# A change to a kernel

A Trainium2 kernel in raw Bass. Each change is traced through the code before it is run; then its result is given, and at the end why.

## The inputs

From the reference program:

~~~python
kernel_name = 'mk_gnn_resnorm_d1_gnn_r8_9e3543'
~~~

The reference program's inputs, by name, type and shape:

~~~text
x: float32 [384, 1024]
src: int32 [6144]
dst: int32 [6144]
edge_type_5: int32 [6144]
L0_gnn_edge_type_weights: float32 [4]
L0_gnn_wq: float32 [1024, 1024]
L0_gnn_bq: float32 [1024]
L0_gnn_wk: float32 [1024, 1024]
L0_gnn_bk: float32 [1024]
L0_gnn_wv: float32 [1024, 1024]
L0_gnn_bv: float32 [1024]
L0_gnn_wiq: float32 [1024, 1024]
L0_gnn_biq: float32 [1024]
L0_gnn_wik: float32 [1024, 1024]
L0_gnn_bik: float32 [1024]
L0_gnn_wiv: float32 [1024, 1024]
L0_gnn_biv: float32 [1024]
L0_gnn_wo: float32 [1024, 1024]
L0_gnn_bo: float32 [1024]
~~~

## The kernel

This version passes the check below. Parts that the changes do not touch are left out, as marked.

~~~python
from contextlib import ExitStack
import concourse.bass as bass
import numpy as np
from concourse import mybir
F32 = mybir.dt.float32
F32R = mybir.dt.float32r
BF16 = mybir.dt.bfloat16
FP16 = mybir.dt.float16
I32 = mybir.dt.int32
ACT = mybir.ActivationFunctionType
ALU = mybir.AluOpType
AX_X = mybir.AxisListType.X
ds = bass.ds
P = 128
N = 384
NT = N // P
F = 1024
KT = F // P
HEADS = 16
D = F // HEADS
PAIRS = HEADS // 2
HALF = 512
ETYPES = 4
LN_EPS = 1e-5
E = 6144
CHUNKS = E // P
GC = 8
GROUPS = CHUNKS // GC
GE = GC * P
PACK = 8
DH = N // PACK
RING = 4
L1_TILES = 3 * KT
IV_TILE = L1_TILES
PAIR_TILE = IV_TILE + KT
WO_TILE = PAIR_TILE + 2 * PAIRS
TILES = WO_TILE + KT
LAST_TILES = TILES - RING
SCORE_PLACES = (1, 3, 4)
LEAD = 2
POOL_COLS = 896
FIRST_COLS = 448
WARM_UP = 22
HALVES = (slice(0, HALF), slice(HALF, F))
V2_PIECES = [[(2 * n + h, HALVES[h]) for h in range(2)] for n in range(NT)]
OUT_PIECES = [[(6, HALVES[0]), (7, HALVES[1])], [(0, HALVES[0]), (1, HALVES[1])],
              [(3, HALVES[0]), (4, slice(HALF, F - HALF // 2)), (2, slice(F - HALF // 2, F))]]
NEG = -3.0e38
SCALE = 1.0 / 8.0
BITS = slice(0, DH)
CODES = slice(DH, 2 * DH)
def gnn_layer(nc, x_t, x_rows, weights, bias_cols, bias_rows, edge_weights, edge_cols, edge_rows,
              key_rows, src_rows, out):
    with ExitStack() as ctx:
        def sb(name, shape, dt):
            return ctx.enter_context(nc.sbuf_tensor(name, shape, dt))
        def sem(name):
            return ctx.enter_context(nc.semaphore(name))
        x_hi, x_lo = sb("x_hi", [P, KT, N], F32R), sb("x_lo", [P, KT, N], F32R)
        att_hi, att_lo = x_hi, x_lo
# ... lines 61 to 63 left out
        pt_hi, pt_lo = h_hi[:, V0 + 4:V0 + 7, :], h_lo[:, V0 + 4:V0 + 7, :]
        w_raw = sb("w_raw", [P, RING, F], F32)
        w_hi, w_lo = sb("w_hi", [P, RING, F], F32R), sb("w_lo", [P, RING, F], F32R)
        v2 = sb("v2", [P, NT, F], F32)
        vp_hi, vp_lo = sb("vp_hi", [P, 2, NT, 3 * D], F32R), sb("vp_lo", [P, 2, NT, 3 * D], F32R)
        probs = sb("probs", [P, 2 * NT, N], F32)
        mask = sb("mask", [P, NT, N], F32)
        ident = sb("ident", [P, P], F32)
        res = sb("res", [P, NT, F], F32)
        row = sb("row", [P, F], F32)
# ... lines 74 to 76 left out
        mean_var = sb("mean_var", [P, NT, 2], F32)
        std = sb("std", [P, NT], F32)
        rstd, shift = sb("rstd", [P, NT], F32), sb("shift", [P, NT], F32)
        v2_flat = v2[:, :, :].rearrange("p a b -> p (a b)")
        h_hi_flat, h_lo_flat = (h[:, :, :].rearrange("p b n -> p (b n)") for h in (h_hi, h_lo))
        def w_part(t, s, cols):
            if isinstance(t, int) and t >= LAST_TILES:
                place = slice((t - LAST_TILES) * F + cols.start, (t - LAST_TILES) * F + cols.stop)
                return h_hi_flat[:, place], h_lo_flat[:, place]
            return w_hi[:, s, cols], w_lo[:, s, cols]
        def x_raw(s):
            return v2_flat[:, 2 * N * s:2 * N * (s + 1)].rearrange("p (k n) -> p k n", k=2)
# ... lines 89 to 107 left out
        iota_i = sb("iota_i", [P, N], I32)
# ... lines 109 to 112 left out
        mov = sb("mov", [P, GC, 2 * DH], BF16)
# ... lines 114 to 120 left out
        tab_i = sb("tab_i", [P, NT, DH], I32)
        ident4 = sb("ident4", [P, P], F32)
        diag = picked.rearrange("p c d -> p (c d)").rearrange("p (t n) -> p t n", t=NT)
        field = probs[:, 0:NT, :].bitcast(I32).rearrange("p t (d r) -> p t d r", r=PACK)
        pick1 = probs[:, 0:NT, :]
        codes = probs[:, NT:2 * NT, :]
        bank = [ctx.enter_context(nc.psum_tensor(f"bank{i}", [P, HALF], F32)) for i in range(8)]
        acc = bank[6:8]
        score_bank = [bank[i] for i in (0, 1, 2, 3, 4, 0)]
        pt_bank = [bank[i] for i in (3, 4, 2)]
        gather_ps = bank[5][:, 0:GC * DH].rearrange("p (c d) -> p c d", c=GC)
        scatter_ps, last_scatter_ps = (b[:, 0:NT * 2 * DH].rearrange("p (t d) -> p t d", t=NT)
                                       for b in (bank[4], acc[1]))
        def v_pair(a):
            return v2[:, :, ds(a * P, P)].rearrange("p n (h d) -> p n h d", h=2)
        def v_split(vp, par):
            return vp[:, par, :, :].rearrange("p n (z d) -> p n z d", z=3)[:, :, 0:3:2, :]
        raw_loaded = [sem(f"raw_loaded{s}") for s in range(RING)]
        x_loaded = [sem(f"x_loaded{s}") for s in range(4)]
        small_loaded = sem("small_loaded")
# ... lines 141 to 149 left out
        acc_free = sem("acc_free")
# ... lines 151 to 156 left out
        soft_a, soft_b, soft_pos = sem("soft_a"), sem("soft_b"), sem("soft_pos")
        mask_built = sem("mask_built")
        v2_acc, v2_ready = sem("v2_acc"), sem("v2_ready")
        vp_hi_done, vp_lo_done = sem("vp_hi_done"), sem("vp_lo_done")
        scores_seen = sem("scores_seen")
        scores_ready, masked, exp_done, probs_ready = (
            sem(n) for n in ("scores_ready", "masked", "exp_done", "probs_ready"))
        pt_ready, pt_hi_done, pt_lo_done, pv_done = (
            sem(n) for n in ("pt_ready", "pt_hi_done", "pt_lo_done", "pv_done"))
        att_hi_done, att_lo_done = sem("att_hi_done"), sem("att_lo_done")
        res_ready = sem("res_ready")
        y_ready, var_ready, std_ready, rstd_ready, left_ready, right_ready = (
            sem(n) for n in ("y_ready", "var_ready", "std_ready", "rstd_ready", "left_ready", "right_ready"))
        stored = sem("stored")
        dve_step = sem("dve_step")
        act_step = sem("act_step")
# ... lines 173 to 175 left out
        def _(sp):
            def first_tile(s):
                sp.dma_start(w_raw[:, s, :], weights[s, :, :]).then_inc(raw_loaded[s], 16)
            def load_tile(t, s):
                sp.wait_ge(w_hi_done, t - RING + 1)
                sp.wait_ge(w_lo_dve, t - RING + 1)
                sp.wait_ge(w_lo_pool, t - RING + 1)
                sp.dma_start(w_raw[:, s, :], weights[ds(t, 1), :, :].rearrange("a p n -> (a p) n"))\
                  .then_inc(raw_loaded[s], 16)
            def load_rows(g, slot):
                sp.dma_start(keyb[:, slot, :], key_rows[ds(g, 1), :].to_broadcast([P, GE]))\
                  .then_inc(rows_loaded, 16)
                sp.dma_start(srcb[:, slot, :], src_rows[ds(g, 1), :].to_broadcast([P, GE]))\
                  .then_inc(rows_loaded, 16)
            first_tile(0)
            for p in range(4):
                sp.dma_start(x_raw(p), x_t[:, 2 * p:2 * p + 2, :]).then_inc(x_loaded[p], 16)
            first_tile(1)
            sp.dma_start(bcol[:, :], bias_cols).then_inc(small_loaded, 16)
            sp.dma_start(ew[:, :], edge_weights.to_broadcast([P, ETYPES])).then_inc(small_loaded, 16)
            sp.wait_ge(edge_prep, 1)
            sp.dma_start(key_rows.rearrange("g (c e) -> (g c) e", e=P), er_key[:, :]).then_inc(scratch_stored, 16)
            sp.dma_start(src_rows.rearrange("g (c e) -> (g c) e", e=P), er_src[:, :]).then_inc(scratch_stored, 16)
            first_tile(2)
            sp.wait_ge(scratch_stored, 32)
            load_rows(0, 0)
            first_tile(3)
            sp.dma_start(row[:, :], bias_rows[0:1, :].to_broadcast([P, F])).then_inc(biv_loaded, 16)
            with sp.Fori(1, GROUPS) as g:
                sp.wait_ge(rows_loaded, 32 * g)
                sp.wait_ge(mov_ready, g)
                load_rows(g, ds(g % 2, 1))
                for s in range(RING):
                    load_tile(4 * g + s, s)
            with sp.Fori(GROUPS, TILES // RING) as g:
                for s in range(RING):
                    load_tile(4 * g + s, s)
            for n in range(NT):
                for h, ready in enumerate((left_ready, right_ready)):
                    half = slice(h * HALF, (h + 1) * HALF)
                    sp.wait_ge(ready, n + 1)
                    sp.dma_start(out[n * P:(n + 1) * P, half], res[:, n, half]).then_inc(stored, 16)
            sp.wait_ge(stored, 16 * 2 * NT)
        @block.gpsimd
        def _(pool):
            nc.gpsimd.iota(iota_i[:, :], pattern=[[1, N]], base=0, channel_multiplier=0).then_inc(consts, 1)
            nc.gpsimd.iota(node_i[:, :], pattern=[[P, NT]], base=0, channel_multiplier=1).then_inc(consts, 1)
            nc.gpsimd.memset(later[:, :], 1.0).then_inc(pool_step, 1)
            nc.gpsimd.memset(ident[:, :], 0.0).then_inc(pool_step, 1)
            pool.wait_ge(pool_step, 2)
            nc.gpsimd.affine_select(out=later[:, :], in_=later[:, :], compare_op=ALU.is_gt, fill=0.0, base=0,
                                    pattern=[[1, GE]], channel_multiplier=-1).then_inc(consts, 1)
            nc.gpsimd.affine_select(out=ident[:, :], in_=ident[:, :], compare_op=ALU.not_equal, fill=1.0, base=0,
                                    pattern=[[1, P]], channel_multiplier=-1).then_inc(consts, 1)
            for t in range(LEAD):
                pool.wait_ge(w_hi_done, t + 1)
                nc.gpsimd.tensor_tensor(w_lo[:, t, 0:FIRST_COLS], w_raw[:, t, 0:FIRST_COLS],
                                        w_hi[:, t, 0:FIRST_COLS].bitcast(F32), ALU.subtract).then_inc(w_lo_pool, 1)
            def low_part(t, s):
                pool.wait_ge(w_hi_done, t + 1)
                hi, lo = w_part(t, s, slice(0, POOL_COLS))
                nc.gpsimd.tensor_tensor(lo, w_raw[:, s, 0:POOL_COLS], hi.bitcast(F32), ALU.subtract)\
                    .then_inc(w_lo_pool, 1)
            def v_low(a, par):
                pool.wait_ge(vp_hi_done, a + 1)
                for n in range(NT):
                    ins = nc.gpsimd.tensor_tensor(v_split(vp_lo, par)[:, n, :, :], v_pair(a)[:, n, :, :],
                                                  v_split(vp_hi, par)[:, n, :, :].bitcast(F32), ALU.subtract)
                ins.then_inc(vp_lo_done, 1)
            with pool.Fori(0, (PAIR_TILE - IV_TILE + L1_TILES) // RING) as g:
                for s in range(RING):
                    low_part(RING * g + (s + LEAD), (s + LEAD) % RING)
            def step(j, par):
                t = PAIR_TILE + 2 * j
                s0 = (2 * par + LEAD) % RING
                if not (isinstance(j, int) and j == 0):
                    v_low(j - 1, 1 - par)
                low_part(t + LEAD, s0)
                low_part(t + LEAD + 1, s0 + 1)
            step(0, 0)
            step(1, 1)
            pool.wait_ge(res_loaded, 16)
            pool.wait_ge(bo_loaded, 16)
            for n in range(NT):
                nc.gpsimd.tensor_tensor(res[:, n, :], res[:, n, :], row[:, :], ALU.add).then_inc(res_ready, 1)
            with pool.Fori(1, PAIRS // 2) as jj:
                step(2 * jj, 0)
                step(2 * jj + 1, 1)
            step(PAIRS, 0)
            for t in range(LAST_TILES, TILES):
                low_part(t, t % RING)
        @block.scalar
        def _(act):
            act.dma_start(er[:, :, :], edge_rows).then_inc(edges_loaded, 16)
            act.dma_start(ec[:, :, :], edge_cols).then_inc(edges_loaded, 16)
            act.wait_ge(consts_dve, 1)
            nc.scalar.activation(std[:, 0:1], ident4[:, 0:1], ACT.Copy)
            def high_part(t, s, raws):
                act.wait_ge(raw_loaded[s], 16 * raws)
                nc.scalar.activation(w_part(t, s, slice(0, F))[0], w_raw[:, s, :], ACT.Copy).then_inc(w_hi_done, 1)
            def split(t, s, raws):
                act.wait_ge(tile_done, t - RING + 1)
                high_part(t, s, raws)
            high_part(0, 0, 1)
            for s in range(4):
                act.wait_ge(x_loaded[s], 16)
                nc.scalar.activation(x_hi[:, 2 * s:2 * s + 2, :], x_raw(s), ACT.Copy).then_inc(x_hi_done, 1)
            high_part(1, 1, 1)
            act.wait_ge(small_loaded, 32)
            act.wait_ge(consts_dve, 2)
            def group(g, first=False):
                for s in range(RING):
                    t = RING * g + s
                    high_part(t + LEAD, (s + LEAD) % RING, g + 1 + (s + LEAD) // RING)
                    act.wait_ge(tile_done, t + 1)
                    nc.scalar.activation(h_hi[:, ds(t, 1), :].rearrange("p a n -> p (a n)"), acc[s % 2][:, 0:N],
                                         ACT.Identity, bias=bcol[:, ds(t, 1)]).then_inc(acc_hi, 1)
# ... lines 293 to 302 left out
                    if s == 3:
                        for c in range(2):
                            act.wait_ge(act_step, 2 * g + 2)
                            part = edge_hot[:, GC // 2 * c:GC // 2 * (c + 1), :]
                            ins = nc.scalar.activation(part, part, ACT.Relu, bias=1.0, scale=-1.0)
# ... lines 308 to 311 left out
            nc.scalar.activation(ew_abs[:, :], ew[:, :], ACT.Abs).then_inc(act_step, 1)
            act.wait_ge(act_step, 2 * GROUPS + 1)
            nc.scalar.activation(ew_exp[:, :], ew_abs[:, :], ACT.Exp, scale=-1.0).then_inc(act_step, 1)
            act.wait_ge(act_step, 2 * GROUPS + 2)
            nc.scalar.activation(ew_ln[:, :], ew_exp[:, :], ACT.Ln, bias=1.0).then_inc(soft_a, 1)
            for t in range(IV_TILE, PAIR_TILE):
                split(t + LEAD, (t + LEAD) % RING, (t + LEAD) // RING + 1)
            def evacuate(t, u, slot, which):
                act.wait_ge(tile_done, t + 1)
                nc.scalar.activation(qk_hi[:, 2 * slot + which, :], acc[which][:, 0:N], ACT.Identity,
                                     bias=bcol[:, ds(u, 1)]).then_inc(acc_hi, 1)
            def att_high(a):
                act.wait_ge(pv_done, 2 * NT * (a + 1))
                nc.scalar.activation(att_hi[:, ds(a, 1), :].rearrange("p a n -> p (a n)"), bank[5][:, 0:N],
                                     ACT.Copy).then_inc(att_hi_done, 1)
            def v_high(a, par):
                nc.scalar.activation(v_split(vp_hi, par), v_pair(a), ACT.Copy).then_inc(vp_hi_done, 1)
            def exps(a, tiles=range(2 * NT)):
                for i in tiles:
                    act.wait_ge(masked, 2 * NT * a + (i + 1))
                    nc.scalar.activation(probs[:, i, :], probs[:, i, :], ACT.Exp, bias=neg_max[:, i:i + 1],
                                         scale=-1.0, accum_out=row_sum[:, i:i + 1]).then_inc(exp_done, 1)
            def pt_high(a, groups):
                for g in groups:
                    act.wait_ge(pt_ready, 2 * NT * a + (g + 1))
                    if g >= NT:
                        act.wait_ge(pv_done, 2 * NT * a + (g - NT + 1))
                    nc.scalar.activation(pt_hi[:, g % 3, :], pt_bank[g % 3][:, 0:N], ACT.Copy)\
                        .then_inc(pt_hi_done, 1)
            def step(j, par, first=0):
                t = PAIR_TILE + 2 * j
                a = j - 1
                s0 = (2 * par + LEAD) % RING
                raws = (t + LEAD) // RING + 1 if isinstance(j, int) else first
                attend = not (isinstance(j, int) and j < 1)
                split(t + LEAD, s0, raws)
                if attend:
                    if isinstance(j, int) and a == 0:
                        act.wait_ge(v2_ready, 2 * NT)
                        act.dma_start(res[:, :, :], x_rows).then_inc(res_loaded, 16)
                        act.dma_start(row[:, :], bias_rows[1:2, :].to_broadcast([P, F])).then_inc(bo_loaded, 16)
                    v_high(a, 1 - par)
                    if not (isinstance(j, int) and j < 2):
                        att_high(a - 1)
                    exps(a)
                evacuate(t, L1_TILES + 2 * j, par, 0)
                if attend:
                    pt_high(a, range(2 * NT - 1))
                evacuate(t + 1, L1_TILES + 1 + 2 * j, par, 1)
                if attend:
                    pt_high(a, range(2 * NT - 1, 2 * NT))
                split(t + LEAD + 1, s0 + 1, raws)
            step(0, 0)
            step(1, 1)
            with act.Fori(1, PAIRS // 2) as jj:
                step(2 * jj, 0, first=jj + (PAIR_TILE + LEAD) // RING + 1)
                step(2 * jj + 1, 1, first=jj + (PAIR_TILE + 2 + LEAD) // RING + 1)
            a = PAIRS - 1
            split(WO_TILE + 2, 2, (WO_TILE + 2) // RING + 1)
            v_high(a, 1)
            att_high(a - 1)
            exps(a, range(0, 3))
            split(WO_TILE + 3, 3, (WO_TILE + 3) // RING + 1)
            exps(a, range(3, 6))
            pt_high(a, (0, 1))
            act.wait_ge(tile_done, WO_TILE)
            for i in range(RING):
                if i == 2:
                    pt_high(a, (4, 5))
                if i == 3:
                    att_high(a)
                high_part(LAST_TILES + i, i, LAST_TILES // RING + 1)
                if i == 0:
                    pt_high(a, (2, 3))
            for n in range(NT):
                act.wait_ge(var_ready, n + 1)
                nc.scalar.activation(std[:, n:n + 1], mean_var[:, n, 1:2], ACT.Sqrt, bias=LN_EPS)\
                    .then_inc(std_ready, 1)
                act.wait_ge(rstd_ready, n + 1)
                right = res[:, n, HALF:F]
                nc.scalar.activation(right, right, ACT.Identity, bias=shift[:, n:n + 1], scale=rstd[:, n:n + 1])\
                    .then_inc(right_ready, 1)
        @block.vector
        def _(dve):
            steps = [0, 0]
            def then_settle(ins):
                steps[1] += 1
                ins.then_inc(dve_step, 1)
                dve.wait_ge(dve_step, steps[0] + steps[1])
            def new_part(before):
                steps[0], steps[1] = before, 0
            nc.vector.memset(ident4[:, :], 0.0).then_inc(consts_dve, 1)
            nc.vector.memset(vp_hi[:, :, :, D:2 * D].bitcast(F32), 0.0)
            nc.vector.memset(vp_lo[:, :, :, D:2 * D].bitcast(F32), 0.0).then_inc(acc_free, 2)
            nc.vector.memset(table[:, :, :], 0.0).then_inc(gathered, 1)
            nc.vector.memset(one_i[:, :], 1).then_inc(mov_ready, 1)
            dve.wait_ge(edges_loaded, 32)
            then_settle(nc.vector.tensor_copy(er_src[:, :], er[:, 0, :]))
            nc.vector.scalar_tensor_tensor(out=er_key[:, :], in0=er[:, 0, :], scalar=float(N), in1=er[:, 1, :],
                                           op0=ALU.mult, op1=ALU.add).then_inc(edge_prep, 1)
            def low_part(t, s, cols=POOL_COLS):
                dve.wait_ge(w_hi_done, t + 1)
                hi, lo = w_part(t, s, slice(cols, F))
                nc.vector.tensor_tensor(lo, w_raw[:, s, cols:F], hi.bitcast(F32), ALU.subtract)\
                    .then_inc(w_lo_dve, 1)
# ... lines 417 to 452 left out
            def count_later(g, slot, chunks):
                for c in chunks:
                    n = GE - P * c
                    dve.wait_ge(dve_step, steps[0] + steps[1] - 2)
                    steps[1] += 1
                    nc.vector.scalar_tensor_tensor(
                        out=unread[:, c % 3, 0:n], in0=keyb[:, slot, P * c:GE].rearrange("p a e -> p (a e)"),
                        scalar=key[:, ds(GC * g + c, 1)], in1=later[:, 0:n],
                        op0=ALU.is_equal, op1=ALU.mult, accum_out=n_later[:, c:c + 1]).then_inc(dve_step, 1)
# ... lines 462 to 483 left out
            def add_to_table(g, sums):
                dve.wait_ge(scattered, g)
                then_settle(nc.vector.tensor_tensor(table[:, :, :], sums, table[:, :, :], ALU.add))
                nc.vector.tensor_copy(table_bits[:, :, :], table[:, :, BITS]).then_inc(table_ready, 1)
            def evacuate(t, s):
                dve.wait_ge(acc_hi, t + 1)
                nc.vector.scalar_tensor_tensor(
                    out=h_lo[:, ds(t, 1), :].rearrange("p a n -> p (a n)"), in0=acc[s % 2][:, 0:N],
                    scalar=bcol[:, ds(t, 1)],
                    in1=h_hi[:, ds(t, 1), :].rearrange("p a n -> p (a n)").bitcast(F32),
                    op0=ALU.add, op1=ALU.subtract).then_inc(acc_free, 1)
# ... lines 495 to 514 left out
            STEPS_PER_GROUP = 6 + GC
# ... lines 516 to 520 left out
            def lows(t):
                low_part(t + LEAD, (t + LEAD) % RING)
# ... lines 523 to 554 left out
            for n in range(NT):
                for h in range(2):
# ... lines 557 to 560 left out
                    nc.vector.tensor_tensor(v2[:, n, h * HALF:(h + 1) * HALF], bank[2 * n + h][:, :],
                                            row[:, h * HALF:(h + 1) * HALF], ALU.add).then_inc(v2_ready, 1)
            def evacuate_pair(u, slot, which):
                dve.wait_ge(acc_hi, u + 1)
                nc.vector.scalar_tensor_tensor(
                    out=qk_lo[:, 2 * slot + which, :], in0=acc[which][:, 0:N], scalar=bcol[:, ds(u, 1)],
                    in1=qk_hi[:, 2 * slot + which, :].bitcast(F32),
                    op0=ALU.add, op1=ALU.subtract).then_inc(acc_free, 1)
            def att_low(a):
                dve.wait_ge(att_hi_done, a + 1)
                nc.vector.tensor_tensor(att_lo[:, ds(a, 1), :].rearrange("p a n -> p (a n)"), bank[5][:, 0:N],
                                        att_hi[:, ds(a, 1), :].rearrange("p a n -> p (a n)").bitcast(F32),
                                        ALU.subtract).then_inc(att_lo_done, 1)
            def mask_scores(a, i):
                dve.wait_ge(scores_ready, 2 * NT * a + (i + 1))
                dve.sem_inc(scores_seen, 1)
                nc.vector.tensor_tensor_reduce(out=probs[:, i, :], in0=score_bank[i][:, 0:N], in1=mask[:, i // 2, :],
                                               scale=-SCALE, scalar=3.0e38, op0=ALU.add, op1=ALU.min,
                                               accum_out=neg_max[:, i:i + 1]).then_inc(masked, 1)
            def normalise(a, tiles):
                dve.wait_ge(exp_done, 2 * NT * a + (tiles[-1] + 1))
                cols = slice(tiles[0], tiles[-1] + 1)
                then_settle(nc.vector.reciprocal(row_inv[:, cols], row_sum[:, cols]))
                for i in tiles:
                    nc.vector.tensor_scalar(probs[:, i, :], probs[:, i, :], row_inv[:, i:i + 1], None,
                                            ALU.mult).then_inc(probs_ready, 1)
            def pt_low(a, groups):
                for g in groups:
                    dve.wait_ge(pt_hi_done, 2 * NT * a + (g + 1))
                    nc.vector.tensor_tensor(pt_lo[:, g % 3, :], pt_bank[g % 3][:, 0:N],
                                            pt_hi[:, g % 3, :].bitcast(F32), ALU.subtract)\
                        .then_inc(pt_lo_done, 1)
            def softmax(a):
                if not (isinstance(a, int) and a == 0):
                    dve.wait_ge(pt_ready, 2 * NT * a)
                mask_scores(a, 0)
                mask_scores(a, 1)
                if not (isinstance(a, int) and a == 0):
                    att_low(a - 1)
                mask_scores(a, 2)
                mask_scores(a, 3)
                normalise(a, (0, 1))
                mask_scores(a, 4)
                mask_scores(a, 5)
                normalise(a, (2, 3))
                normalise(a, (4,))
                normalise(a, (5,))
            def step(j, par):
                t = PAIR_TILE + 2 * j
                a = j - 1
                s0 = (2 * par + LEAD) % RING
                attend = not (isinstance(j, int) and j < 1)
                low_part(t + LEAD, s0)
                if attend:
                    softmax(a)
                evacuate_pair(L1_TILES + 2 * j, par, 0)
                if attend:
                    pt_low(a, range(2 * NT - 1))
                evacuate_pair(L1_TILES + 1 + 2 * j, par, 1)
                if attend:
                    pt_low(a, range(2 * NT - 1, 2 * NT))
                low_part(t + LEAD + 1, s0 + 1)
            SOFTMAX_STEPS = 4
            step(0, 0)
            step(1, 1)
# ... lines 626 to 637 left out
            for i in range(RING):
                if i == 2:
                    pt_low(a, (4, 5))
                if i == 3:
                    att_low(a)
                low_part(LAST_TILES + i, i)
                if i == 0:
                    pt_low(a, (2, 3))
            dve.wait_ge(res_ready, NT)
            for n in range(NT):
                for i, (b, cols) in enumerate(OUT_PIECES[n]):
                    part = res[:, n, cols]
                    dve.wait_ge(y_ready, 2 * n + i + 1)
                    then_settle(nc.vector.tensor_tensor(part, bank[b][:, 0:cols.stop - cols.start], part, ALU.add))
                    ins = nc.vector.bn_stats(stats[:, n, 6 * i:6 * i + 6], part)
                then_settle(ins)
                nc.vector.bn_aggr(mean_var[:, n, :], stats[:, n, 0:6 * i + 6]).then_inc(var_ready, 1)
                dve.wait_ge(std_ready, n + 1)
                then_settle(nc.vector.reciprocal(rstd[:, n:n + 1], std[:, n:n + 1]))
                nc.vector.scalar_tensor_tensor(out=shift[:, n:n + 1], in0=mean_var[:, n, 0:1], scalar=-1.0,
                                               in1=rstd[:, n:n + 1], op0=ALU.mult, op1=ALU.mult)\
                    .then_inc(rstd_ready, 1)
                left = res[:, n, 0:HALF]
                nc.vector.tensor_scalar(left, left, mean_var[:, n, 0:1], rstd[:, n:n + 1],
                                        ALU.subtract, ALU.mult).then_inc(left_ready, 1)
        @block.tensor
        def _(pe):
            def tile_ready(t):
                pe.wait_ge(w_lo_dve, t + 1)
                pe.wait_ge(w_lo_pool, t + 1)
            def by_outputs(out_ps, s, k, moving_hi, moving_lo):
                cols = slice(k * P, (k + 1) * P)
                pe.matmul(out_ps, w_hi[:, s, cols], moving_hi, start=(k == 0), stop=False)
                pe.matmul(out_ps, w_hi[:, s, cols], moving_lo, start=False, stop=False)
                return pe.matmul(out_ps, w_lo[:, s, cols], moving_hi, start=False, stop=(k == KT - 1))
# ... lines 673 to 682 left out
            def gather(g):
                pe.wait_ge(table_ready, g)
                pe.wait_ge(at_ready, g)
                for c in range(GC):
                    for t in range(NT):
                        ins = pe.matmul(gather_ps[:, c, :], node_hot[:, t, c * P:(c + 1) * P], table_bits[:, t, :],
                                        start=(t == 0), stop=(t == NT - 1))
                ins.then_inc(gathered, 1)
            def scatter(g, sums):
                pe.wait_ge(a_ready, g)
                pe.wait_ge(mov_ready, g + 1)
                for t in range(NT):
                    for c in range(GC):
                        ins = pe.matmul(sums[:, t, :], edge_hot[:, c, t * P:(t + 1) * P], mov[:, c, :],
                                        start=(c == 0), stop=(c == GC - 1))
                ins.then_inc(scattered, 1)
# ... lines 699 to 718 left out
            for k in range(KT):
                t = IV_TILE + k
                tile_ready(t)
                if k == 0:
                    pe.wait_ge(acc_free, L1_TILES + 1)
                if k == KT - 1:
                    pe.wait_ge(acc_free, L1_TILES + 2)
                for n in range(NT):
                    if k == 0 and n == 2:
# ... lines 728 to 731 left out
                    if k == KT - 1:
                        last[0].then_inc(v2_acc, 1)
                        if n < NT - 1:
                            last[1].then_inc(v2_acc, 1)
                last[1].then_inc(tile_done, 1)
                if k == 0:
                    pe.wait_ge(acc_free, L1_TILES + 2)
                    scatter(GROUPS, last_scatter_ps)
            pe.wait_ge(table_ready, GROUPS)
            def scores(a, par, b):
                q = slice(b * P, (b + 1) * P)
                if b == 2:
                    pe.wait_ge(masked, 2 * NT * a + 1)
                for n, (left, right) in enumerate(((qk_hi, qk_hi), (qk_hi, qk_lo), (qk_lo, qk_hi))):
                    for h in range(2):
                        i = 2 * b + h
                        rows = slice(h * D, (h + 1) * D)
                        ins = pe.matmul(score_bank[i][:, 0:N], left[rows, 2 * par, q], right[rows, 2 * par + 1, :],
                                        start=(n == 0), stop=(n == 2))
                        if n == 2:
                            ins.then_inc(scores_ready, 1)
            def transposes(a, g):
                h, m = divmod(g, NT)
                pe.wait_ge(probs_ready, 2 * NT * a + (2 * NT - 1 + h))
                for b in range(NT):
                    ins = pe.transpose(pt_bank[g % 3][:, b * P:(b + 1) * P],
                                       probs[:, 2 * b + h, m * P:(m + 1) * P], ident[:, :])
                ins.then_inc(pt_ready, 1)
            def values(a, par, g):
                h, m = divmod(g, NT)
                if g == 0:
                    pe.wait_ge(vp_lo_done, a + 1)
                    if not (isinstance(a, int) and a == 0):
                        pe.wait_ge(att_lo_done, a)
                pe.wait_ge(pt_lo_done, 2 * NT * a + (g + 1))
                cols = slice(h * D, h * D + 2 * D)
                for n, (left, right) in enumerate(((vp_hi, pt_hi), (vp_hi, pt_lo), (vp_lo, pt_hi))):
                    ins = pe.matmul(bank[5][:, 0:N], left[:, par, m, cols], right[:, g % 3, :],
                                    start=(g == 0 and n == 0), stop=(g == 2 * NT - 1 and n == 2))
                ins.then_inc(pv_done, 1)
            def step(j, par):
                start = isinstance(j, int) and j < 1
                more = not (isinstance(j, int) and j < 2)
                a = j - 1
                t = PAIR_TILE + 2 * j
                for which in range(2):
                    tile_ready(t + which)
                    pe.wait_ge(acc_free, L1_TILES + 2 * j + (which + 1))
                    for k in range(KT):
                        ins = by_outputs(acc[which][:, 0:N], 2 * par + which, k, h_hi[:, which * KT + k, :],
                                         h_lo[:, which * KT + k, :])
                        if k == KT - 1:
                            ins.then_inc(tile_done, 1)
                        if start:
                            continue
                        if which == 0:
                            if more and k == 0:
                                values(a - 1, par, 2 * NT - 2)
                            if more and k == 1:
                                values(a - 1, par, 2 * NT - 1)
                            if k == 1:
                                pe.wait_ge(acc_free, L1_TILES + 2 + 2 * j)
                                if isinstance(a, int) and a == 0:
                                    pe.wait_ge(v2_ready, 2 * NT)
                            if k in SCORE_PLACES:
                                scores(a, 1 - par, SCORE_PLACES.index(k))
                        else:
                            if k >= 4:
                                values(a, 1 - par, k - 4)
                            if k >= 2:
                                transposes(a, k - 2)
# ... lines 803 to 807 left out
            def project(n, k, pieces=slice(None)):
                if n == 0:
                    tile_ready(WO_TILE + k)
                    pe.wait_ge(att_lo_done, k + 1)
                cols = slice(n * P, (n + 1) * P)
                return by_nodes(OUT_PIECES[n][pieces], WO_TILE + k, att_hi[:, k, cols], att_lo[:, k, cols],
                                k == 0, k == KT - 1)
            a = PAIRS - 1
            values(a - 1, 0, 2 * NT - 2)
            values(a - 1, 0, 2 * NT - 1)
            pe.wait_ge(acc_free, L1_TILES + 2 + 2 * PAIRS)
            for k in range(NT):
                scores(a, 1, k)
                project(0, k)
            pe.wait_ge(masked, 2 * NT * PAIRS)
            project(1, 0)
            project(1, 1)
# ... lines 825 to 832 left out
            values(a, 1, 4)
            project(1, 5)
            values(a, 1, 5)
            project(2, 0)
            project(2, 1)
            project(2, 2)
            for k in range(6, KT):
                last = project(0, k)
            for ins in last:
                ins.then_inc(y_ready, 1)
            for k in range(6, KT):
                last = project(1, k)
            for ins in last:
                ins.then_inc(y_ready, 1)
            for i in range(len(OUT_PIECES[2])):
                for k in range(3, KT):
                    last = project(2, k, slice(i, i + 1))
                last[0].then_inc(y_ready, 1)
_OUT = (N, F)
def kernel(x, src, dst, edge_type_5, L0_gnn_edge_type_weights, L0_gnn_wq, L0_gnn_bq, L0_gnn_wk, L0_gnn_bk,
# ... lines 853 to 856 left out
    def by_out(w):
        return np.asarray(w).reshape(KT, P, KT, P).transpose(0, 3, 2, 1).reshape(KT, P, F)
    def by_in(w):
        return np.asarray(w).T.reshape(KT, P, F)
# ... lines 861 to 880 left out
    args = [nc.dram_tensor(n, v.shape, mybir.dt.from_np(v.dtype), kind="ExternalInput").ap()
            for n, v in arrays.items()]
    key_rows = nc.dram_tensor("key_rows", (GROUPS, GE), F32, kind="Internal").ap()
    src_rows = nc.dram_tensor("src_rows", (GROUPS, GE), FP16, kind="Internal").ap()
    out = nc.dram_tensor("out", _OUT, F32, kind="ExternalOutput").ap()
# ... lines 886 to 889 left out
~~~

## The check

Each version is built for the chip and then run in the instruction-level simulator with its race detector on. The run must end, and the outputs must be finite and agree with the reference within bounds. A version can fail by a data race, a semaphore race, a deadlock, NaN or inf, wrong values, a read of memory that it has not written, or a refusal by the build. The simulator fills memory that was never written with NaN and refuses most reads of bytes that still belong to an earlier tile.

## Change 1, to the kernel above

~~~diff
--- before.py
+++ after.py
@@ -44,7 +44,7 @@
 HALVES = (slice(0, HALF), slice(HALF, F))
 V2_PIECES = [[(2 * n + h, HALVES[h]) for h in range(2)] for n in range(NT)]
 OUT_PIECES = [[(6, HALVES[0]), (7, HALVES[1])], [(0, HALVES[0]), (1, HALVES[1])],
-              [(3, HALVES[0]), (4, slice(HALF, F - HALF // 2)), (2, slice(F - HALF // 2, F))]]
+              [(2, HALVES[0]), (3, slice(HALF, F - HALF // 2)), (4, slice(F - HALF // 2, F))]]
 NEG = -3.0e38
 SCALE = 1.0 / 8.0
 BITS = slice(0, DH)
@@ -65,7 +65,8 @@
         w_raw = sb("w_raw", [P, RING, F], F32)
         w_hi, w_lo = sb("w_hi", [P, RING, F], F32R), sb("w_lo", [P, RING, F], F32R)
         v2 = sb("v2", [P, NT, F], F32)
-        vp_hi, vp_lo = sb("vp_hi", [P, 2, NT, 3 * D], F32R), sb("vp_lo", [P, 2, NT, 3 * D], F32R)
+        vp = sb("vp", [P, 2, NT, 6 * D], F32R)
+        EVEN_HIGH, EVEN_LOW, ODD_LOW, ODD_HIGH, ZERO, ODD_AGAIN = range(6)
         probs = sb("probs", [P, 2 * NT, N], F32)
         mask = sb("mask", [P, NT, N], F32)
         ident = sb("ident", [P, P], F32)
@@ -121,20 +122,24 @@
         tab_i = sb("tab_i", [P, NT, DH], I32)
         ident4 = sb("ident4", [P, P], F32)
         diag = picked.rearrange("p c d -> p (c d)").rearrange("p (t n) -> p t n", t=NT)
+        att_half = iota_i[:, :].bitcast(F32)
+        att_sum = mov[:, :, :].rearrange("p c d -> p (c d)").bitcast(F32)
         field = probs[:, 0:NT, :].bitcast(I32).rearrange("p t (d r) -> p t d r", r=PACK)
         pick1 = probs[:, 0:NT, :]
         codes = probs[:, NT:2 * NT, :]
         bank = [ctx.enter_context(nc.psum_tensor(f"bank{i}", [P, HALF], F32)) for i in range(8)]
         acc = bank[6:8]
-        score_bank = [bank[i] for i in (0, 1, 2, 3, 4, 0)]
-        pt_bank = [bank[i] for i in (3, 4, 2)]
+        score_bank = [bank[i] for i in (0, 1, 2, 3, 0, 1)]
+        pt_bank = [bank[i] for i in (2, 3)]
+        out_bank = [bank[i] for i in (4, 5)]
         gather_ps = bank[5][:, 0:GC * DH].rearrange("p (c d) -> p c d", c=GC)
         scatter_ps, last_scatter_ps = (b[:, 0:NT * 2 * DH].rearrange("p (t d) -> p t d", t=NT)
                                        for b in (bank[4], acc[1]))
         def v_pair(a):
             return v2[:, :, ds(a * P, P)].rearrange("p n (h d) -> p n h d", h=2)
-        def v_split(vp, par):
-            return vp[:, par, :, :].rearrange("p n (z d) -> p n z d", z=3)[:, :, 0:3:2, :]
+        def v_slots(par, first, last):
+            step = last - first
+            return vp[:, par, :, :].rearrange("p n (z d) -> p n z d", z=6)[:, :, first:last + 1:step, :]
         raw_loaded = [sem(f"raw_loaded{s}") for s in range(RING)]
         x_loaded = [sem(f"x_loaded{s}") for s in range(4)]
         small_loaded = sem("small_loaded")
@@ -157,16 +162,17 @@
         soft_a, soft_b, soft_pos = sem("soft_a"), sem("soft_b"), sem("soft_pos")
         mask_built = sem("mask_built")
         v2_acc, v2_ready = sem("v2_acc"), sem("v2_ready")
-        vp_hi_done, vp_lo_done = sem("vp_hi_done"), sem("vp_lo_done")
+        vp_hi_done, vp_done = sem("vp_hi_done"), sem("vp_done")
         scores_seen = sem("scores_seen")
         scores_ready, masked, exp_done, probs_ready = (
             sem(n) for n in ("scores_ready", "masked", "exp_done", "probs_ready"))
         pt_ready, pt_hi_done, pt_lo_done, pv_done = (
             sem(n) for n in ("pt_ready", "pt_hi_done", "pt_lo_done", "pv_done"))
+        half_done, sum_done = sem("half_done"), sem("sum_done")
         att_hi_done, att_lo_done = sem("att_hi_done"), sem("att_lo_done")
         res_ready = sem("res_ready")
-        y_ready, var_ready, std_ready, rstd_ready, left_ready, right_ready = (
-            sem(n) for n in ("y_ready", "var_ready", "std_ready", "rstd_ready", "left_ready", "right_ready"))
+        y_ready, var_ready, std_ready, rstd_ready, out_act, out_dve = (
+            sem(n) for n in ("y_ready", "var_ready", "std_ready", "rstd_ready", "out_act", "out_dve"))
         stored = sem("stored")
         dve_step = sem("dve_step")
         act_step = sem("act_step")
@@ -211,9 +217,11 @@
                 for s in range(RING):
                     load_tile(4 * g + s, s)
             for n in range(NT):
-                for h, ready in enumerate((left_ready, right_ready)):
-                    half = slice(h * HALF, (h + 1) * HALF)
-                    sp.wait_ge(ready, n + 1)
+                for h, half in enumerate(HALVES):
+                    if n < NT - 1:
+                        sp.wait_ge(out_act, 2 * n + h + 1)
+                    else:
+                        sp.wait_ge((out_dve, out_act)[h], (1, 2 * n + 1)[h])
                     sp.dma_start(out[n * P:(n + 1) * P, half], res[:, n, half]).then_inc(stored, 16)
             sp.wait_ge(stored, 16 * 2 * NT)
         @block.gpsimd
@@ -238,10 +246,17 @@
                     .then_inc(w_lo_pool, 1)
             def v_low(a, par):
                 pool.wait_ge(vp_hi_done, a + 1)
+                highs, lows = v_slots(par, EVEN_HIGH, ODD_HIGH), v_slots(par, EVEN_LOW, ODD_LOW)
                 for n in range(NT):
-                    ins = nc.gpsimd.tensor_tensor(v_split(vp_lo, par)[:, n, :, :], v_pair(a)[:, n, :, :],
-                                                  v_split(vp_hi, par)[:, n, :, :].bitcast(F32), ALU.subtract)
-                ins.then_inc(vp_lo_done, 1)
+                    nc.gpsimd.tensor_tensor(lows[:, n, :, :], v_pair(a)[:, n, :, :],
+                                            highs[:, n, :, :].bitcast(F32), ALU.subtract)
+                nc.gpsimd.tensor_copy(v_slots(par, ODD_AGAIN - 1, ODD_AGAIN)[:, :, 1, :],
+                                      highs[:, :, 1, :].bitcast(F32)).then_inc(vp_done, 1)
+            def att_low(a):
+                pool.wait_ge(att_hi_done, a + 1)
+                nc.gpsimd.tensor_tensor(att_lo[:, ds(a, 1), :].rearrange("p a n -> p (a n)"), att_sum,
+                                        att_hi[:, ds(a, 1), :].rearrange("p a n -> p (a n)").bitcast(F32),
+                                        ALU.subtract).then_inc(att_lo_done, 1)
             with pool.Fori(0, (PAIR_TILE - IV_TILE + L1_TILES) // RING) as g:
                 for s in range(RING):
                     low_part(RING * g + (s + LEAD), (s + LEAD) % RING)
@@ -250,6 +265,8 @@
                 s0 = (2 * par + LEAD) % RING
                 if not (isinstance(j, int) and j == 0):
                     v_low(j - 1, 1 - par)
+                if not (isinstance(j, int) and j < 2):
+                    att_low(j - 2)
                 low_part(t + LEAD, s0)
                 low_part(t + LEAD + 1, s0 + 1)
             step(0, 0)
@@ -262,8 +279,10 @@
                 step(2 * jj, 0)
                 step(2 * jj + 1, 1)
             step(PAIRS, 0)
-            for t in range(LAST_TILES, TILES):
-                low_part(t, t % RING)
+            for i in range(RING):
+                if i == RING - 1:
+                    att_low(PAIRS - 1)
+                low_part(LAST_TILES + i, i)
         @block.scalar
         def _(act):
             act.dma_start(er[:, :, :], edge_rows).then_inc(edges_loaded, 16)
@@ -320,12 +339,17 @@
                 act.wait_ge(tile_done, t + 1)
                 nc.scalar.activation(qk_hi[:, 2 * slot + which, :], acc[which][:, 0:N], ACT.Identity,
                                      bias=bcol[:, ds(u, 1)]).then_inc(acc_hi, 1)
+            def att_half_out(a, h):
+                pe_groups = 2 * NT * a + (NT + NT * h)
+                act.wait_ge(pv_done, pe_groups)
+                here, there = slice(h * D, (h + 1) * D), slice((1 - h) * D, (2 - h) * D)
+                nc.scalar.activation(att_half[here, :], out_bank[h][there, 0:N], ACT.Copy).then_inc(half_done, 1)
             def att_high(a):
-                act.wait_ge(pv_done, 2 * NT * (a + 1))
-                nc.scalar.activation(att_hi[:, ds(a, 1), :].rearrange("p a n -> p (a n)"), bank[5][:, 0:N],
+                act.wait_ge(sum_done, 2 * a + 2)
+                nc.scalar.activation(att_hi[:, ds(a, 1), :].rearrange("p a n -> p (a n)"), att_sum,
                                      ACT.Copy).then_inc(att_hi_done, 1)
             def v_high(a, par):
-                nc.scalar.activation(v_split(vp_hi, par), v_pair(a), ACT.Copy).then_inc(vp_hi_done, 1)
+                nc.scalar.activation(v_slots(par, EVEN_HIGH, ODD_HIGH), v_pair(a), ACT.Copy).then_inc(vp_hi_done, 1)
             def exps(a, tiles=range(2 * NT)):
                 for i in tiles:
                     act.wait_ge(masked, 2 * NT * a + (i + 1))
@@ -336,7 +360,7 @@
                     act.wait_ge(pt_ready, 2 * NT * a + (g + 1))
                     if g >= NT:
                         act.wait_ge(pv_done, 2 * NT * a + (g - NT + 1))
-                    nc.scalar.activation(pt_hi[:, g % 3, :], pt_bank[g % 3][:, 0:N], ACT.Copy)\
+                    nc.scalar.activation(pt_hi[:, g % 3, :], pt_bank[g % 2][:, 0:N], ACT.Copy)\
                         .then_inc(pt_hi_done, 1)
             def step(j, par, first=0):
                 t = PAIR_TILE + 2 * j
@@ -351,15 +375,20 @@
                         act.dma_start(res[:, :, :], x_rows).then_inc(res_loaded, 16)
                         act.dma_start(row[:, :], bias_rows[1:2, :].to_broadcast([P, F])).then_inc(bo_loaded, 16)
                     v_high(a, 1 - par)
-                    if not (isinstance(j, int) and j < 2):
+                    if isinstance(j, int) and j < 2:
+                        exps(a)
+                    else:
+                        att_half_out(a - 1, 1)
+                        exps(a, range(0, 2))
                         att_high(a - 1)
-                    exps(a)
+                        exps(a, range(2, 2 * NT))
                 evacuate(t, L1_TILES + 2 * j, par, 0)
                 if attend:
                     pt_high(a, range(2 * NT - 1))
                 evacuate(t + 1, L1_TILES + 1 + 2 * j, par, 1)
                 if attend:
                     pt_high(a, range(2 * NT - 1, 2 * NT))
+                    att_half_out(a, 0)
                 split(t + LEAD + 1, s0 + 1, raws)
             step(0, 0)
             step(1, 1)
@@ -369,8 +398,10 @@
             a = PAIRS - 1
             split(WO_TILE + 2, 2, (WO_TILE + 2) // RING + 1)
             v_high(a, 1)
+            att_half_out(a - 1, 1)
+            exps(a, range(0, 2))
             att_high(a - 1)
-            exps(a, range(0, 3))
+            exps(a, range(2, 3))
             split(WO_TILE + 3, 3, (WO_TILE + 3) // RING + 1)
             exps(a, range(3, 6))
             pt_high(a, (0, 1))
@@ -378,7 +409,9 @@
             for i in range(RING):
                 if i == 2:
                     pt_high(a, (4, 5))
+                    att_half_out(a, 0)
                 if i == 3:
+                    att_half_out(a, 1)
                     att_high(a)
                 high_part(LAST_TILES + i, i, LAST_TILES // RING + 1)
                 if i == 0:
@@ -388,9 +421,9 @@
                 nc.scalar.activation(std[:, n:n + 1], mean_var[:, n, 1:2], ACT.Sqrt, bias=LN_EPS)\
                     .then_inc(std_ready, 1)
                 act.wait_ge(rstd_ready, n + 1)
-                right = res[:, n, HALF:F]
-                nc.scalar.activation(right, right, ACT.Identity, bias=shift[:, n:n + 1], scale=rstd[:, n:n + 1])\
-                    .then_inc(right_ready, 1)
+                for half in HALVES if n < NT - 1 else HALVES[1:]:
+                    nc.scalar.activation(res[:, n, half], res[:, n, half], ACT.Identity, bias=shift[:, n:n + 1],
+                                         scale=rstd[:, n:n + 1]).then_inc(out_act, 1)
         @block.vector
         def _(dve):
             steps = [0, 0]
@@ -401,8 +434,7 @@
             def new_part(before):
                 steps[0], steps[1] = before, 0
             nc.vector.memset(ident4[:, :], 0.0).then_inc(consts_dve, 1)
-            nc.vector.memset(vp_hi[:, :, :, D:2 * D].bitcast(F32), 0.0)
-            nc.vector.memset(vp_lo[:, :, :, D:2 * D].bitcast(F32), 0.0).then_inc(acc_free, 2)
+            nc.vector.memset(vp[:, :, :, ZERO * D:(ZERO + 1) * D].bitcast(F32), 0.0).then_inc(acc_free, 2)
             nc.vector.memset(table[:, :, :], 0.0).then_inc(gathered, 1)
             nc.vector.memset(one_i[:, :], 1).then_inc(mov_ready, 1)
             dve.wait_ge(edges_loaded, 32)
@@ -566,11 +598,13 @@
                     out=qk_lo[:, 2 * slot + which, :], in0=acc[which][:, 0:N], scalar=bcol[:, ds(u, 1)],
                     in1=qk_hi[:, 2 * slot + which, :].bitcast(F32),
                     op0=ALU.add, op1=ALU.subtract).then_inc(acc_free, 1)
-            def att_low(a):
-                dve.wait_ge(att_hi_done, a + 1)
-                nc.vector.tensor_tensor(att_lo[:, ds(a, 1), :].rearrange("p a n -> p (a n)"), bank[5][:, 0:N],
-                                        att_hi[:, ds(a, 1), :].rearrange("p a n -> p (a n)").bitcast(F32),
-                                        ALU.subtract).then_inc(att_lo_done, 1)
+            def add_halves(a, h):
+                dve.wait_ge(half_done, 2 * a + (h + 1))
+                if h == 0 and not (isinstance(a, int) and a == 0):
+                    dve.wait_ge(att_lo_done, a)
+                here = slice(h * D, (h + 1) * D)
+                nc.vector.tensor_tensor(att_sum[here, :], out_bank[h][here, 0:N], att_half[here, :], ALU.add)\
+                    .then_inc(sum_done, 1)
             def mask_scores(a, i):
                 dve.wait_ge(scores_ready, 2 * NT * a + (i + 1))
                 dve.sem_inc(scores_seen, 1)
@@ -587,7 +621,7 @@
             def pt_low(a, groups):
                 for g in groups:
                     dve.wait_ge(pt_hi_done, 2 * NT * a + (g + 1))
-                    nc.vector.tensor_tensor(pt_lo[:, g % 3, :], pt_bank[g % 3][:, 0:N],
+                    nc.vector.tensor_tensor(pt_lo[:, g % 3, :], pt_bank[g % 2][:, 0:N],
                                             pt_hi[:, g % 3, :].bitcast(F32), ALU.subtract)\
                         .then_inc(pt_lo_done, 1)
             def softmax(a):
@@ -596,7 +630,7 @@
                 mask_scores(a, 0)
                 mask_scores(a, 1)
                 if not (isinstance(a, int) and a == 0):
-                    att_low(a - 1)
+                    add_halves(a - 1, 1)
                 mask_scores(a, 2)
                 mask_scores(a, 3)
                 normalise(a, (0, 1))
@@ -619,6 +653,7 @@
                 evacuate_pair(L1_TILES + 1 + 2 * j, par, 1)
                 if attend:
                     pt_low(a, range(2 * NT - 1, 2 * NT))
+                    add_halves(a, 0)
                 low_part(t + LEAD + 1, s0 + 1)
             SOFTMAX_STEPS = 4
             step(0, 0)
@@ -638,8 +673,9 @@
             for i in range(RING):
                 if i == 2:
                     pt_low(a, (4, 5))
+                    add_halves(a, 0)
                 if i == 3:
-                    att_low(a)
+                    add_halves(a, 1)
                 low_part(LAST_TILES + i, i)
                 if i == 0:
                     pt_low(a, (2, 3))
@@ -657,9 +693,9 @@
                 nc.vector.scalar_tensor_tensor(out=shift[:, n:n + 1], in0=mean_var[:, n, 0:1], scalar=-1.0,
                                                in1=rstd[:, n:n + 1], op0=ALU.mult, op1=ALU.mult)\
                     .then_inc(rstd_ready, 1)
-                left = res[:, n, 0:HALF]
-                nc.vector.tensor_scalar(left, left, mean_var[:, n, 0:1], rstd[:, n:n + 1],
-                                        ALU.subtract, ALU.mult).then_inc(left_ready, 1)
+            left = res[:, n, HALVES[0]]
+            nc.vector.tensor_scalar(left, left, mean_var[:, n, 0:1], rstd[:, n:n + 1],
+                                    ALU.subtract, ALU.mult).then_inc(out_dve, 1)
         @block.tensor
         def _(pe):
             def tile_ready(t):
@@ -754,20 +790,28 @@
                 h, m = divmod(g, NT)
                 pe.wait_ge(probs_ready, 2 * NT * a + (2 * NT - 1 + h))
                 for b in range(NT):
-                    ins = pe.transpose(pt_bank[g % 3][:, b * P:(b + 1) * P],
+                    ins = pe.transpose(pt_bank[g % 2][:, b * P:(b + 1) * P],
                                        probs[:, 2 * b + h, m * P:(m + 1) * P], ident[:, :])
                 ins.then_inc(pt_ready, 1)
             def values(a, par, g):
                 h, m = divmod(g, NT)
                 if g == 0:
-                    pe.wait_ge(vp_lo_done, a + 1)
-                    if not (isinstance(a, int) and a == 0):
-                        pe.wait_ge(att_lo_done, a)
+                    pe.wait_ge(vp_done, a + 1)
+                if m == 0 and not (isinstance(a, int) and a == 0):
+                    pe.wait_ge(sum_done, 2 * a + (h - 1))
                 pe.wait_ge(pt_lo_done, 2 * NT * a + (g + 1))
-                cols = slice(h * D, h * D + 2 * D)
-                for n, (left, right) in enumerate(((vp_hi, pt_hi), (vp_hi, pt_lo), (vp_lo, pt_hi))):
-                    ins = pe.matmul(bank[5][:, 0:N], left[:, par, m, cols], right[:, g % 3, :],
-                                    start=(g == 0 and n == 0), stop=(g == 2 * NT - 1 and n == 2))
+                def product(slots, pt, start=False, stop=False):
+                    rows = D * len(slots)
+                    return pe.matmul(out_bank[h][0:rows, 0:N], vp[:, par, m, slots.start * D:slots.stop * D],
+                                     pt[:, g % 3, :], start=start, stop=stop)
+                both = range(ODD_LOW, ODD_HIGH + 1) if h else range(EVEN_HIGH, EVEN_LOW + 1)
+                high = range(ZERO, ODD_AGAIN + 1) if h else range(EVEN_HIGH, EVEN_HIGH + 1)
+                if m < NT - 1:
+                    product(both, pt_hi, start=(m == 0))
+                    ins = product(high, pt_lo)
+                else:
+                    product(high, pt_lo)
+                    ins = product(both, pt_hi, stop=True)
                 ins.then_inc(pv_done, 1)
             def step(j, par):
                 start = isinstance(j, int) and j < 1
@@ -833,6 +877,7 @@
             values(a, 1, 4)
             project(1, 5)
             values(a, 1, 5)
+            pe.wait_ge(sum_done, 2 * a + 1)
             project(2, 0)
             project(2, 1)
             project(2, 2)
~~~

### Trace

1. The diff, in order.
- `OUT_PIECES[2]` moves from banks 3, 4, 2 to banks 2, 3, 4.
- `vp` replaces `vp_hi`/`vp_lo`, with six 64-column slots.
- `att_half` aliases `iota_i` and `att_sum` aliases `mov`.
- `score_bank` becomes (0,1,2,3,0,1), `pt_bank` (2,3) and `out_bank` (4,5).
- Semaphores `vp_done`, `half_done`, `sum_done`, `out_act` and `out_dve` are new or renamed.
- SP store waits change.
- Pool: `v_low` gains a copy, and `att_low` moves here from Vector.
- Scalar: `att_half_out` is new, `att_high` reads `att_sum`, `exps` is split, and the final normalisation does both halves for n<2.
- Vector: one memset of the zero slot, `add_halves`, `g % 2` banks, and a single last `left`.
- PE: `values` is rewritten, and `sum_done` is awaited before `project(2, 0)`.

2. Views. `mov` holds 8*96 = 768 bf16, which is 384 fp32 = N. `iota_i` is [128, 384] at 4 bytes. `v_slots(par, 0, 3)` slices 0:4:3 and gives slots 0 and 3. `v_slots(par, 1, 2)` gives 1 and 2. `v_slots(par, 4, 5)[:, :, 1, :]` is slot 5. Slot 4 is zeroed by Vector. All six slots have a writer before `values`: `vp_done` follows the Pool copy, and Pool waited on `vp_hi_done`. The Pool operands are all in SBUF, and each Q7 core rereads only its own partitions.

3. Products. For h=0, `both` covers slots 0 and 1: rows 0..63 receive high*pt_hi and rows 64..127 low*pt_hi. `high` has 64 rows and adds high*pt_lo to rows 0..63. For h=1, `both` is slots 2 and 3, with low in rows 0..63 and high in 64..127; `high` is slots 4 and 5, adding zero and high*pt_lo. The starting product at m=0 covers all 128 rows, so every later row has its bit set. At m=2 the full product comes last and stops the group. The two heads use banks 4 and 5, so neither start clears the other's bits. The arithmetic agrees.

4. Folding. For h=0 Scalar copies `out_bank[0][64:128]` to `att_half[0:64]`, and Vector adds `out_bank[0][0:64]`. For h=1 the sides swap. Vector's inputs are one PSUM and one SBUF tensor, a legal pair. Can Scalar and Vector collide in the bank? `dve.wait_ge(half_done, 2 * a + (h + 1))` puts Vector afterwards.

5. Reuse of `att_half`, `att_sum` and the output banks. `values(a, par, 0)` waits for `sum_done` 2a-1, the h=0 add of a-1; g=3 waits for 2a, the h=1 add. At a=1 these are 1 and 2; at a=7, 13 and 14. Scalar's next copy follows `pv_done`, so it also follows the old add. `att_sum` is rewritten only after `att_lo_done` reaches a, which implies that both `att_high` and Pool's `att_low` of a-1 have read it. The old bytes of `mov` were read by PE before its attention products, and the chain through `pv_done` closes that.

6. Could the new waits cycle? Step j on Scalar: `att_half_out(a-1, 1)` needs PE's `values(a-1, 5)`, which runs at k=1 of the same step before the scores. `att_high(a-1)` follows two exps; Vector reaches `add_halves(a-1, 1)` after two masks, and those need only the first scores. Pool's `att_low(j-2)` then proceeds, and its following `low_part` calls feed tiles not needed by those first scores. No cycle appears there.

7. Transpose banks, now two. In `step`, k=2 and 3 issue transposes 0 and 1 into banks 2 and 3. At k=4, `values(...,0)` waits for `pt_lo_done` 6a+1 before transpose 2 overwrites bank 2. At k=7, `values(...,3)` precedes transpose 5. Vector read each bank after Scalar, so both are finished. The next step's values 4 and 5 precede its scores b=1 into banks 2 and 3. The tail's transposes are in left-out lines and are not judged.

8. Score banks. Old (0,1,2,3,4,0) reused only bank 0, for i=5. New (0,1,2,3,0,1) reuses bank 0 for i=4 and bank 1 for i=5. The guard is unchanged: `if b == 2: pe.wait_ge(masked, 2 * NT * a + 1)`. For a=0 it passes at `masked` = 1, meaning only `mask_scores(0, 0)` has completed. That protects bank 0. Bank 1 is still the input of `mask_scores(0, 1)`, whose completion raises `masked` to 2.

9. Does something else order PE's i=5 matmul after that read? At b=2, n=0, h=0 writes bank 0 and h=1 writes bank 1 with `start=True`, with no wait between. In `step`, b=1 is at k=3 and b=2 at k=4; between them is `by_outputs` for k=4, which has no wait. The waits at k=1, `acc_free` 26+2j, `v2_ready` at a=0 and, from j=2 on, `pt_lo_done` 6a in `values`, concern work before `softmax(a)`. `tile_ready(t)` for which=0 comes earlier still. `scores_seen` is incremented before the mask instruction is issued and is not awaited in `scores`, whose body is fully printed. For a middle pair, a=3, the guard is 19 and 20 is needed. For the tail, a=7, the guard is 43 and 44 is needed; `project(0, 1)` waits for tile WO_TILE+1 and `att_lo_done` 2, both older than that mask. The read of bank 1 is unordered with the write.

10. Could Vector always be finished by then? PE does fifteen or so matmuls between b=0 and b=2, so the second mask may often finish in time, but nothing enforces it. When PE does block on the guard, it is released exactly as Vector turns to bank 1. PSUM also makes this a bank conflict: the Trainium skill's PSUM page says that a TensorE write and a VectorE read of one bank and quadrant at once raise `PSUM_COLLISION`, and that the hardware does not arbitrate. Lost scores could result besides the reported race.

11. Remaining places. `project(1, ...)` reuses banks 0 and 1 after `masked` 48. `project(2, ...)` reuses bank 4 after `sum_done` 15, the h=0 add of pair 7, and banks 2 and 3 after `pt_lo_done` 48 in `values(a, 1, 5)`. Stores wait for `out_act` 1..4, then `out_dve` 1 and `out_act` 5, matching five Scalar increments and one Vector one. The last `left` reads `rstd` after its settle. These close.

12. The forecast is a data race on bank 1: PE's score i=5 against Vector's `mask_scores(a, 1)`, first possible at a=0. No earlier certain failure was found. The remaining doubt is whether the detector reports an unordered pair whose timings happen not to overlap.

Verdict before the run: it fails with a data race (chance of passing: 13 in 100).

### Result

The version failed with a data race.

~~~text
PsumBankConflict: PSUM bank conflict (core 0): PE WRITE(bank1) and the earlier DVE READ(bank1) both use PSUM bank 1, partitions 0-31, and nothing orders them: the earlier instruction is DVE instruction #249 and engine PE is only synchronized with DVE instructions through #248.
Prior Instruction I-1400 : DVE TENSOR_TENSOR_REDUCE_ADD_MIN out=[dt.float32@probs_set+384:[[2304, 128], [1, 384]], dt.float32@neg_max_set+1:[[6, 128], [1, 1]]] in=[dt.float32@bank1_set:[[512, 128], [1, 384]], dt.float32@mask_set:[[1152, 128], [1, 384]], 300000000000000000000000000000000000000, -0.125] isa_opcode=174 verify=True op_name=TENSOR_TENSOR_REDUCE_ADD_MIN rd1_en=True subdim=0 shape=CustomDveShape.TTSS imm2=0.0 row=1 perf_max=0 stateful=False 
Current Instruction I-2399 :  PE Matmult out=[dt.float32@bank1_set:[[512, 128], [1, 384]]] in=[dt.float32r@h_hi_set+596352:[[9216, 64], [1, 384]], dt.float32r@h_hi_set+596224:[[9216, 64], [1, 128]]] start_tensor_calc=True stop_tensor_calc=False tile_size=(64, 128) tile_position=(64, 0) 
~~~

## Trying a fix

Steps 8 and 9 found it. DVE I-1400, with neg_max offset 1, is `mask_scores(0, 1)`; PE I-2399 starts score i=5. Offset 596224 is partition 64, slot 16, column 256: h=1, b=2. The guard must count both masks.

~~~diff
--- before.py
+++ after.py
@@ -778,5 +778,5 @@
                 q = slice(b * P, (b + 1) * P)
                 if b == 2:
-                    pe.wait_ge(masked, 2 * NT * a + 1)
+                    pe.wait_ge(masked, 2 * NT * a + 2)
                 for n, (left, right) in enumerate(((qk_hi, qk_hi), (qk_hi, qk_lo), (qk_lo, qk_hi))):
                     for h in range(2):
~~~

The higher count puts both bank reads before either b=2 matmul, for every pair and the tail. No cycle arises: `mask_scores(a, 1)` needs only the b=0 scores and precedes `add_halves` in Vector order. Printed transposes and output-bank reuse appear ordered. The remaining risk is a second fault hidden by the early stop, above all in the left-out tail transposes, which now share two banks. Chance of passing: 87 in 100.

The patched version passed the check.

The pass confirms that the count of two masks clears the reported conflict and that no further fault shows under this check, the left-out tail transposes included; the patched version was not run on a chip. The patch cures the fault. It gives up a small overlap: score i=4 needs only the first mask for bank 0 but now waits for the second too. Keeping the wait for 6a+1 at `b == 2` and adding one for 6a+2 ahead of the first h=1 matmul would keep it for the first of i=4's three matmuls, untested.

## Why change 1 failed

One wait guards two score matmul groups, so its count has to cover the later of the two reads: bank 0 is free at 6a+1, bank 1 at 6a+2. The guard `if b == 2: pe.wait_ge(masked, 2 * NT * a + 1)` was kept from the kernel before the change. There bank 4 served i=4 and only bank 0 was reused, by i=5, so 6a+1 was enough.

A chip is exposed too when the accesses overlap: the Trainium skill's PSUM page says that a TensorE write and a VectorE read of one bank and quadrant raise `PSUM_COLLISION`, without arbitration, and that such a read mostly gets wrong data. No chip run is shown.

The trace in hindsight. Steps 8 and 9 decided it and hold: 6a+1 against the needed 6a+2, with no other wait in `scores`. Step 10's fifteen matmuls recount as 3+3+6+3. The result settles step 12's doubt whether the detector reports such an unordered pair. The patched version, which changes only the guard, also bears out under this check the closures on product slots, folding, the two transpose banks and the stores. Step 7 set the tail's transposes aside as left out. Vector's masks of the tail pair are not printed either, so for a=7 step 9 and the patch rest on those masks keeping the order of `softmax`; the pass shows no fault there. Step 5 did not look at the old readers of `iota_i`, some of which may stand in left-out lines; the pass shows no fault there. Step 11 found no second fault, and none showed once the first was gone.

To carry over. When a rotation of banks or buffers is shortened, list for each reused one which reader last holds it, and see that each new write is ordered after that reader. Where one wait guards several of them, its count must cover the latest of those readers; separate waits, each ahead of its own write, serve as well.
